# Fewer one-hot-picked steps in both recurrent layers, with the source-row loads cut to match

A Trainium2 kernel in raw Bass, reviewed for correctness before it was run.

## The reference

~~~python
import numpy as np
import jax
import jax.numpy as jnp
def _softmax(x, axis=-1):
    return jax.nn.softmax(x, axis=axis)
def _gelu(x):
    return jax.nn.gelu(x, approximate=True)
def _silu(x):
    return jax.nn.silu(x)
def _sigmoid(x):
    return jax.nn.sigmoid(x)
def _layernorm(x, axis=-1, eps=1e-05):
    m = jnp.mean(x, axis=axis, keepdims=True)
    v = jnp.var(x, axis=axis, keepdims=True)
    return (x - m) / jnp.sqrt(v + eps)
def _scatter_add(tgt, idx, src, axis=0):
    return tgt.at[idx].add(src)
def _segment_sum(src, seg, n):
    return jax.ops.segment_sum(src, seg, n)
kernel_name = 'mk_gnn_resnorm_d2_gnn_r64_6af5fe'
def setup_inputs(seed: int=0):
    np.random.seed(seed)
    _w = jnp.asarray
    def _rec_inputs():
        import jax
        import jax.numpy as jnp
        _gk = jax.random.key(seed)
        x = -0.0002928 + 1 * jax.random.normal(jax.random.fold_in(_gk, 1), (512, 128), jnp.float32)
        _s = jax.random.randint(jax.random.fold_in(_gk, 2), (8192,), 0, 512, jnp.int32)
        _d = jax.random.randint(jax.random.fold_in(_gk, 3), (8192,), 0, 512, jnp.int32)
        _loop = jnp.arange(512, dtype=jnp.int32)
        src = jnp.concatenate([_s, _d, _loop])
        dst = jnp.concatenate([_d, _s, _loop])
        _o = jnp.argsort(dst, stable=True)
        src = src[_o]
        dst = dst[_o]
        edge_type_3 = jax.random.randint(jax.random.fold_in(_gk, 13), (16896,), 0, 3, jnp.int32)
        edge_weight = jax.random.uniform(jax.random.fold_in(_gk, 14), (16896,), jnp.float32, 0.0, 0.999998)
        return (x, src, dst, edge_type_3, edge_weight)
    x, src, dst, edge_type_3, edge_weight = _rec_inputs()
    def _L0_gnn_setup():
        import jax, jax.numpy as jnp
        import numpy as np
        N = 512
        D = 16
        C = 128
        H = 128
        def _lstm_last(seq, wih, whh, bih, bhh):
            n = seq.shape[1]
            h0 = jnp.zeros((n, wih.shape[0] // 4), seq.dtype)
            b = bih + bhh
            def step(carry, x_t):
                h, c = carry
                g = x_t @ wih.T + h @ whh.T + b
                i, f, gg, o = jnp.split(g, 4, axis=-1)
                c = jax.nn.sigmoid(f) * c + jax.nn.sigmoid(i) * jnp.tanh(gg)
                h = jax.nn.sigmoid(o) * jnp.tanh(c)
                return ((h, c), None)
            (h, _), _ = jax.lax.scan(step, (h0, h0), seq)
            return h
        def _sage_conv(x, src, wih, whh, bih, bhh, wl, bl, wr):
            n, c = x.shape
            d = src.shape[0] // n
            msgs = x[src].reshape(n, d, c)
            aggr = _lstm_last(jnp.swapaxes(msgs, 0, 1), wih, whh, bih, bhh)
            return aggr @ wl.T + bl + x @ wr.T
        key = jax.random.key(seed)
        ks = jax.random.split(key, 20)
        x = jax.random.normal(ks[0], (N, C), dtype=jnp.float32)
        src = jax.random.randint(ks[1], (N * D,), 0, N, dtype=jnp.int32)
        dst = jnp.repeat(jnp.arange(N, dtype=jnp.int32), D)
        edge_index = jnp.stack([src, dst])
        s = 1.0 / np.sqrt(C)
        def mat(k, o, i):
            return jax.random.uniform(k, (o, i), jnp.float32, -s, s)
        def vec(k, o):
            return jax.random.uniform(k, (o,), jnp.float32, -s, s)
        inp = {'x': x, 'edge_index': edge_index}
        for k0, base in [(2, 'conv1'), (10, 'conv2')]:
            inp[f'{base}_wih'] = mat(ks[k0 + 0], 4 * C, C)
            inp[f'{base}_whh'] = mat(ks[k0 + 1], 4 * C, C)
            inp[f'{base}_bih'] = vec(ks[k0 + 2], 4 * C)
            inp[f'{base}_bhh'] = vec(ks[k0 + 3], 4 * C)
            inp[f'{base}_wl'] = mat(ks[k0 + 4], H, C)
            inp[f'{base}_bl'] = vec(ks[k0 + 5], H)
            inp[f'{base}_wr'] = mat(ks[k0 + 6], H, C)
        return inp
    _L0_gnn_all = _L0_gnn_setup()
    _L0_gnn_in = {k: v for k, v in _L0_gnn_all.items() if k in ('conv1_wih', 'conv1_whh', 'conv1_bih', 'conv1_bhh', 'conv1_wl', 'conv1_bl', 'conv1_wr', 'conv2_wih', 'conv2_whh', 'conv2_bih', 'conv2_bhh', 'conv2_wl', 'conv2_bl', 'conv2_wr')}
    del _L0_gnn_all
    def _L1_gnn_setup():
        import jax, jax.numpy as jnp
        import numpy as np
        N_NODES = 50000
        N_EDGES = 12500
        IN_FEATS = 128
        OUT_FEATS = 128
        N_REL = 3
        key = jax.random.key(seed)
        k1, k2, k3, k4, k5, k6 = jax.random.split(key, 6)
        feature = jax.random.normal(k1, (N_NODES, IN_FEATS), dtype=jnp.float32)
        bound = float(np.sqrt(6.0 / IN_FEATS))
        weight = jax.random.uniform(k2, (N_REL, IN_FEATS, OUT_FEATS), dtype=jnp.float32, minval=-bound, maxval=bound)
        norm = jax.random.uniform(k3, (N_EDGES,), dtype=jnp.float32)
        src = jax.random.randint(k4, (N_EDGES,), 0, N_NODES)
        dst = jax.random.randint(k5, (N_EDGES,), 0, N_NODES)
        rel_type = jax.random.randint(k6, (N_EDGES,), 0, N_REL)
        return {'feature': feature, 'weight': weight, 'norm': norm, 'src': src, 'dst': dst, 'rel_type': rel_type}
    _L1_gnn_all = _L1_gnn_setup()
    _L1_gnn_in = {k: v for k, v in _L1_gnn_all.items() if k in ('weight',)}
    del _L1_gnn_all
    return {'x': x, 'src': src, 'dst': dst, 'edge_type_3': edge_type_3, 'edge_weight': edge_weight, 'L0_gnn_conv1_wih': _L0_gnn_in['conv1_wih'], 'L0_gnn_conv1_whh': _L0_gnn_in['conv1_whh'], 'L0_gnn_conv1_bih': _L0_gnn_in['conv1_bih'], 'L0_gnn_conv1_bhh': _L0_gnn_in['conv1_bhh'], 'L0_gnn_conv1_wl': _L0_gnn_in['conv1_wl'], 'L0_gnn_conv1_bl': _L0_gnn_in['conv1_bl'], 'L0_gnn_conv1_wr': _L0_gnn_in['conv1_wr'], 'L0_gnn_conv2_wih': _L0_gnn_in['conv2_wih'], 'L0_gnn_conv2_whh': _L0_gnn_in['conv2_whh'], 'L0_gnn_conv2_bih': _L0_gnn_in['conv2_bih'], 'L0_gnn_conv2_bhh': _L0_gnn_in['conv2_bhh'], 'L0_gnn_conv2_wl': _L0_gnn_in['conv2_wl'], 'L0_gnn_conv2_bl': _L0_gnn_in['conv2_bl'], 'L0_gnn_conv2_wr': _L0_gnn_in['conv2_wr'], 'L1_gnn_weight': _L1_gnn_in['weight']}
def reference(x, src, dst, edge_type_3, edge_weight, L0_gnn_conv1_wih, L0_gnn_conv1_whh, L0_gnn_conv1_bih, L0_gnn_conv1_bhh, L0_gnn_conv1_wl, L0_gnn_conv1_bl, L0_gnn_conv1_wr, L0_gnn_conv2_wih, L0_gnn_conv2_whh, L0_gnn_conv2_bih, L0_gnn_conv2_bhh, L0_gnn_conv2_wl, L0_gnn_conv2_bl, L0_gnn_conv2_wr, L1_gnn_weight):
    import jax
    import jax.numpy as jnp
    def _L0_gnn_ref(x, edge_index, conv1_wih, conv1_whh, conv1_bih, conv1_bhh, conv1_wl, conv1_bl, conv1_wr, conv2_wih, conv2_whh, conv2_bih, conv2_bhh, conv2_wl, conv2_bl, conv2_wr):
        import jax, jax.numpy as jnp
        import numpy as np
        N = 512
        D = 16
        C = 128
        H = 128
        def _lstm_last(seq, wih, whh, bih, bhh):
            n = seq.shape[1]
            h0 = jnp.zeros((n, wih.shape[0] // 4), seq.dtype)
            b = bih + bhh
            def step(carry, x_t):
                h, c = carry
                g = x_t @ wih.T + h @ whh.T + b
                i, f, gg, o = jnp.split(g, 4, axis=-1)
                c = jax.nn.sigmoid(f) * c + jax.nn.sigmoid(i) * jnp.tanh(gg)
                h = jax.nn.sigmoid(o) * jnp.tanh(c)
                return ((h, c), None)
            (h, _), _ = jax.lax.scan(step, (h0, h0), seq)
            return h
        def _sage_conv(x, src, wih, whh, bih, bhh, wl, bl, wr):
            n, c = x.shape
            d = src.shape[0] // n
            msgs = x[src].reshape(n, d, c)
            aggr = _lstm_last(jnp.swapaxes(msgs, 0, 1), wih, whh, bih, bhh)
            return aggr @ wl.T + bl + x @ wr.T
        src = edge_index[0]
        h = _sage_conv(x, src, conv1_wih, conv1_whh, conv1_bih, conv1_bhh, conv1_wl, conv1_bl, conv1_wr)
        h = jax.nn.relu(h)
        out = _sage_conv(h, src, conv2_wih, conv2_whh, conv2_bih, conv2_bhh, conv2_wl, conv2_bl, conv2_wr)
        return out
    def _L1_gnn_ref(feature, weight, norm, src, dst, rel_type):
        import jax, jax.numpy as jnp
        import numpy as np
        N_NODES = 50000
        N_EDGES = 12500
        IN_FEATS = 128
        OUT_FEATS = 128
        N_REL = 3
        hr = jnp.einsum('ni,rio->rno', feature, weight)
        msg = hr[rel_type, src] * norm[:, None]
        h = jax.ops.segment_sum(msg, dst, num_segments=feature.shape[0])
        return jax.nn.relu(h)
    edge_index = jnp.stack([src, dst])
    x = _layernorm(x + _L0_gnn_ref(x, edge_index, L0_gnn_conv1_wih, L0_gnn_conv1_whh, L0_gnn_conv1_bih, L0_gnn_conv1_bhh, L0_gnn_conv1_wl, L0_gnn_conv1_bl, L0_gnn_conv1_wr, L0_gnn_conv2_wih, L0_gnn_conv2_whh, L0_gnn_conv2_bih, L0_gnn_conv2_bhh, L0_gnn_conv2_wl, L0_gnn_conv2_bl, L0_gnn_conv2_wr), axis=-1)
    x = _layernorm(x + _L1_gnn_ref(x, L1_gnn_weight, edge_weight, src, dst, edge_type_3), axis=-1)
    return x
_drawn_inputs = setup_inputs
def setup_inputs(seed=0):
    import zlib
    import numpy as np
    out = dict(_drawn_inputs(seed))
    spreads = {}
    factors = {'L0_gnn_conv1_whh': 7.393, 'L0_gnn_conv1_bih': 4.515, 'L0_gnn_conv1_bhh': 4.999}
    for name, (base, spread) in spreads.items():
        noise = np.random.default_rng([zlib.crc32(name.encode()), seed]).standard_normal(out[name].shape)
        drawn = base * np.exp(spread * noise) if base else spread * noise
        out[name] = jnp.asarray(drawn.astype(out[name].dtype))
    for name, factor in factors.items():
        out[name] = (out[name] * factor).astype(out[name].dtype)
    return out
~~~

## The kernel before

This version passed the check below.

Parts that the change does not touch are left out, as marked.

~~~python
from contextlib import ExitStack
import numpy as np
import concourse.bass as bass
from concourse import mybir
F32 = mybir.dt.float32
F16 = mybir.dt.float16
I32 = mybir.dt.int32
ACT = mybir.ActivationFunctionType
ALU = mybir.AluOpType
P = 128
H_SCALE = 2.0 ** 8
W_SCALE = 2.0 ** 7
G_SCALE = H_SCALE * W_SCALE
X_SCALE = 2.0 ** 4
WX_SCALE = G_SCALE / X_SCALE
EPS = 1e-5
LO = 32
WARM = 18
STEPS = 33
MODES = ("XXP" + "GGGP" * 6 + "G" * 6, "PPP" + "GGGP" * 6 + "G" * 6)
GATE_I, GATE_F, GATE_G, GATE_O = range(4)
BANKS = ((GATE_I, GATE_F), (GATE_G, GATE_O))
def build_program(nc, x, src, rel, turned_x, direct_rows, step_columns, src_cols, rel_cols, dst_cols, norm_cols,
                  bias_columns, bias_rows, turned_wih, turned_whh, turned_lin, bl, rgcn_w, out):
    N, C = x.shape
    E = src.shape[0]
    T = E // N
    NR = rgcn_w.shape[0]
    K = N // P
    G = 4 * C
    HN = N // 2
    DEEP, XDEEP = 5, 2
    def steps_of(modes):
        return [(l, t) for l in range(2) for t in range(T) if MODES[l][t] in modes]
    by_rows, by_x, from_x = steps_of("G"), steps_of("X"), steps_of("XP")
    fetched = steps_of("GX")
    by_pick = steps_of("P")
    PICKED = sorted({t for _, t in by_pick}, key=lambda t: (t < 2, t))
    tabled = [l for l in range(2) if "G" in MODES[l]]
    SLOTS = DEEP * K if by_rows else 12
    def of_x(l, t):
        return MODES[l][t] in "XP"
    def x_turn(l, t):
        return from_x.index((l, t))
    def x_slot(l, t, k):
        return by_x.index((l, t)) % XDEEP * K + k
    def x_fills(l, t):
        return by_x.index((l, t)) // XDEEP + 1
    def row_slot(l, t, k):
        return by_rows.index((l, t)) % DEEP * K + k
    def row_fills(l, t):
        return by_rows.index((l, t)) // DEEP + 1
    TILES = E // P
    NM = 12
    GR = NM // 2
    BLOCKS = TILES // NM + 1
    SIZES = (GR,) + (NM,) * (BLOCKS - 2) + (TILES - GR - NM * (BLOCKS - 2),)
    ENDS = ((0, GR),) + ((0, GR, NM),) * (BLOCKS - 2) + ((0, 4, 6),)
    PE_TILES = (6, 5, 4, 5, 4, 5, 4, 5, 4, 5, 5, 4)
    NPE, NG = max(PE_TILES), max(size - by_pe for size, by_pe in zip(SIZES, PE_TILES))
    FIRST = tuple(sum(SIZES[:c]) for c in range(BLOCKS))
    PE_FIRST = tuple(sum(PE_TILES[:c]) for c in range(BLOCKS + 1))
    PT = PE_FIRST[BLOCKS]
    GT = TILES - PT
    PICK_BLOCKS = (0, 5, 9, BLOCKS)
    PICK_PIECES = (3, 4, 1)
    AHEAD = 4
    EDGES_UNDER_WAY = 2
    assert C == P and len(PE_TILES) == BLOCKS and N == G and NM <= SLOTS and T == STEPS
    assert MODES[1][:2] == "PP" and MODES[0][:2] == "XX" and 2 in PICKED
    gate_table = [nc.dram_tensor(f"gate_table{l}", (N, G), F32, kind="Internal").ap() for l in range(2)]
    msg_table = nc.dram_tensor("msg_table", (N, NR * C), F32, kind="Internal").ap()
    msg_rows = msg_table.rearrange("n (r c) -> (n r) c", c=C)
    code_table = nc.dram_tensor("code_table", (PT, P), F16, kind="Internal").ap()
    with ExitStack() as ctx:
        early, recurrent_only = ctx.enter_context(ExitStack()), ctx.enter_context(ExitStack())
        def sb_early(name, shape, dt):
            return early.enter_context(nc.sbuf_tensor(name, shape, dt))
        def sb_recurrent(name, shape, dt):
            return recurrent_only.enter_context(nc.sbuf_tensor(name, shape, dt))
        def sb(name, shape, dt):
            return ctx.enter_context(nc.sbuf_tensor(name, shape, dt))
        def sem(name):
            return ctx.enter_context(nc.semaphore(name))
        def pair(name):
            return [sem(f"{name}_{h}") for h in range(2)]
        gates = ctx.enter_context(nc.psum_tensor("gates", [P, 2, 2, 2 * HN], F32))
        work = ctx.enter_context(nc.psum_tensor("work", [P, 4, 512], F32))
        gate_bank = [gates[:, b // 2, b % 2, :] for b in range(4)]
        table_bank = [[gate_bank[2], gate_bank[3], work[:, 2, :], work[:, 3, :]],
                      [gate_bank[0], gate_bank[1], gate_bank[2], work[:, 2, :]]]
        row_bank = [work[:, 0, :], work[:, 1, :]]
        sage_bank = [work[:, 2, 0:HN], work[:, 1, 0:HN]]
        x_bank = [gate_bank[3][:, 0:HN], work[:, 3, 0:HN]]
        pick_pair = {(1, 1): (gate_bank[3], work[:, 3, :])}
        sum_bank = [work[:, b, 0:HN] for b in (3, 2)]
        o_bank = [work[:, b, 0:HN] for b in (2, 3)]
        turned_bank = [work[:, b, 0:HN] for b in (1, 0)]
        whhT = [sb_early(f"whhT{l}", [P, G], F32) for l in range(2)]
        lin_in = sb_early("lin_in", [P, 4, C], F32)
        src_direct = sb_early("src_direct", [P, len(PICKED), N], I32)
        bias_in = sb_early("bias_in", [2, 2, G], F32)
        early.close()
        pick_onehot = [sb("pick_onehot0", [P, K, PE_FIRST[PICK_BLOCKS[1]] * P], F16)]
        msg_hi = sb("msg_hi", [P, AHEAD, GR, C], F16)
        wih_hi = [sb_recurrent(f"wih_hi{l}", [P, G], F16) for l in (1, 0)][::-1]
        wih_lo = [sb_recurrent(f"wih_lo{l}", [P, G], F16) for l in range(2)]
        src_onehot = sb_recurrent("src_onehot", [P, len(PICKED), K, N], F16)
        x_hi = sb_recurrent("x_hi", [P, K, C], F16)
        x_lo = sb_recurrent("x_lo", [P, K, C], F16)
        xg_hi = sb_recurrent("xg_hi", [P, 2, N], F16)
        xg_lo = sb_recurrent("xg_lo", [P, 2, N], F16)
        act_g = sb_recurrent("act_g", [P, 2, HN], F32)
        act_if = sb_recurrent("act_if", [P, 2, 2 * HN], F32)
        act_o = sb_recurrent("act_o", [P, 2, HN], F32)
        tanh_c = sb_recurrent("tanh_c", [P, 2, HN], F32)
        prod_ig = sb_recurrent("prod_ig", [P, 2, HN], F32)
        prod_fc = sb_recurrent("prod_fc", [P, 2, HN], F32)
        cell = sb_recurrent("cell", [P, 2, HN], F32)
        recurrent_only.close()
        last_onehot = sb("pick_onehot2", [P, K, (PT - PE_FIRST[PICK_BLOCKS[2]]) * P], F16)
        msg_lo = sb("msg_lo", [P, AHEAD, GR, C], F16)
        edge_rows = sb("edge_rows", [P, 2, NG, C], F32)
        msg_full = sb("msg_full", [P, 2, GR, C], F32)
        table2_sb = sb("table2_sb", [P, K, NR * C], F32)
        picked = sb("picked", [P, 2, NPE * P], F16)
        x2 = sb("x2", [P, K, C], F32)
        yT = sb("yT", [P, N], F32)
        aggT = sb("aggT", [P, N], F32)
        x2_hi = sb("x2_hi", [P, K, C], F16)
        x2_lo = sb("x2_lo", [P, K, C], F16)
        result = sb("result", [P, K, C], F32)
        kept_free = sb("kept_free", [P, 9216 // 4], F32)
        x_nodes = sb("x_nodes", [P, K, C], F32)
        pick_onehot += [sb("pick_onehot1", [P, K, (PE_FIRST[PICK_BLOCKS[2]] - PE_FIRST[PICK_BLOCKS[1]]) * P], F16), last_onehot]
        bias_parts = sb("bias_parts", [P, 2, G], F16)
        bias_in_cols = sb("bias_in_cols", [P, 2, 2, 4], F32)
        bias_cols = sb("bias_cols", [P, 2, 4], F32)
        bl1_col = sb("bl1_col", [P, 1], F32)
        bl2_col = sb("bl2_col", [P, 1], F32)
        bl2_rows = sb("bl2_rows", [P, C], F32)
        rgcn_sb = sb("rgcn_sb", [P, NR, C], F32)
        src_steps = sb("src_steps", [P, T, K], I32)
        src_edges = sb("src_edges", [P, GT], I32)
        rel_edges = sb("rel_edges", [P, GT], I32)
        msg_index = sb("msg_index", [P, GT], I32)
        src_tiles = sb("src_tiles", [PT, P], I32)
        rel_picked = sb("rel_picked", [P, PT], I32)
        norm_scaled = sb("norm_scaled", [P, PT], F32)
        pick_scale = sb("pick_scale", [P, NR, PT], F32)
        code_tiles = sb("code_tiles", [PT, P], F16)
        dst_edges = sb("dst_edges", [P, TILES], I32)
        norm_edges = sb("norm_edges", [P, TILES], F32)
        dst_f = sb("dst_f", [P, TILES], F32)
        ident = sb("ident", [P, P], F32)
        mean_of_rows = sb("mean_of_rows", [P, P], F32)
        ones16 = sb("ones16", [P, P], F16)
        zeros16 = sb("zeros16", [P, 512], F16)
        node_iota_i = sb("node_iota_i", [P, N], I32)
        node_iota = sb("node_iota", [P, N], F16)
        block_iota_i = sb("block_iota_i", [P, K], I32)
        block_iota = sb("block_iota", [P, K], F32)
        xT = sb("xT", [P, N], F32)
        xT_biased = sb("xT_biased", [P, N], F32)
        rgcn_centred = sb("rgcn_centred", [P, NR * C], F32)
        wihT = [sb(f"wihT{l}", [P, G], F32) for l in range(2)]
        whh_hi = [sb(f"whh_hi{l}", [P, G], F16) for l in range(2)]
        whh_lo = [sb(f"whh_lo{l}", [P, G], F16) for l in range(2)]
        linT = sb("linT", [P, 4, C], F32)
        rows = sb("rows", [P, SLOTS, G], F32)
        table_sb = rows[:, 0:K, :]
        h_full = sb("h_full", [P, 2, HN], F32)
        h_hi = sb("h_hi", [P, 2, HN], F16)
        h_lo = sb("h_lo", [P, 2, HN], F16)
        h1T = sb("h1T", [P, N], F32)
        pause = sb("pause", [P, 256], F32)
        stats = sb("stats", [P, K, 6], F32)
        mean_var = sb("mean_var", [P, K, 2], F32)
        eps_col = sb("eps_col", [P, 1], F32)
        std = sb("std", [P, K], F32)
# ... lines 181 to 219 left out
        xg_lo_ready = sem("xg_lo_ready")
        whh_hi_ready = sem("whh_hi_ready")
        whh_lo_ready = sem("whh_lo_ready")
        lin_ready = sem("lin_ready")
        warm_ready = sem("warm_ready")
        projected = sem("projected")
        table_taken = pair("table_taken")
        table_stored = sem("table_stored")
        x_landed = [sem(f"x_landed{s}") for s in range(XDEEP * K)]
        landed = [sem(f"landed{s}") for s in range(DEEP * K)]
        gates0 = pair("gates0")
        gates1 = pair("gates1")
        gates_o = pair("gates_o")
        if_ready = pair("if_ready")
        g_ready = pair("g_ready")
        o_ready = pair("o_ready")
        ig_ready = pair("ig_ready")
        c_ready = pair("c_ready")
        tanh_ready = pair("tanh_ready")
        h_hi_ready = pair("h_hi_ready")
        h_full_ready = pair("h_full_ready")
        h_lo_ready = pair("h_lo_ready")
        sage_done = sem("sage_done")
        h1T_ready = sem("h1T_ready")
        ln = sem("ln")
        ln_std = sem("ln_std")
        x2_ready = sem("x2_ready")
        residual_ready = sem("residual_ready")
        mean_ready = sem("mean_ready")
        centred_ready = sem("centred_ready")
        turned_sum_done = sem("turned_sum_done")
        yT_ready = pair("yT_ready")
        msg_projected = sem("msg_projected")
        msg_taken = pair("msg_taken")
        msg_stored = sem("msg_stored")
        x2_hi_ready = sem("x2_hi_ready")
        x2_lo_ready = sem("x2_lo_ready")
        rgcn_hi_ready = sem("rgcn_hi_ready")
        rgcn_lo_ready = sem("rgcn_lo_ready")
        scales_ready = sem("scales_ready")
        x2_picked = sem("x2_picked")
        picked_taken = sem("picked_taken")
        multiplied = sem("multiplied")
        first_relation = sem("first_relation")
        second_relation = sem("second_relation")
        relations_added = sem("relations_added")
        edge_rows_in = [[sem(f"edge_rows_in{b}_{n}") for n in range(NG)] for b in range(2)]
        pick_onehot_ready = sem("pick_onehot_ready")
        msg_free = sem("msg_free")
        rows_taken = sem("rows_taken")
        msg_hi_ready = sem("msg_hi_ready")
        msg_lo_ready = sem("msg_lo_ready")
        onehot_ready = sem("onehot_ready")
        aggT_ready = sem("aggT_ready")
        agg_turned = sem("agg_turned")
        result_ready = sem("result_ready")
        result_stored = sem("result_stored")
        def tiles_of(c):
            return [(True, n) for n in range(PE_TILES[c])] + [(False, n) for n in range(SIZES[c] - PE_TILES[c])]
        def pool_first(c):
            return FIRST[c] - PE_FIRST[c]
        def edge_column(c, m):
            by_pe, n = tiles_of(c)[m]
            column = PE_FIRST[c] + n if by_pe else PT + pool_first(c) + n
            return slice(column, column + 1)
        def slot_fills(c, n):
            return sum(SIZES[b] - PE_TILES[b] > n for b in range(c % 2, c + 1, 2))
        def pick_region(c):
            region = sum(c >= b for b in PICK_BLOCKS[1:])
            return region, PE_FIRST[c] - PE_FIRST[PICK_BLOCKS[region]]
        def pick_parts(c):
            half = (PE_TILES[c] + 1) // 2
            return (0, half), (half, PE_TILES[c])
        product_bank = [gate_bank[0], gate_bank[1], work[:, 0, :], work[:, 2, :], work[:, 3, :], gate_bank[2]]
        def product_banks(c):
            return product_bank if c + 1 < BLOCKS else [*product_bank[:3], gate_bank[2]]
        def relation(c, n, r):
            return product_banks(c)[n][:, r * C:(r + 1) * C]
        def groups():
            return [(k, *group) for k, group in enumerate((c, first, end) for c, ends in enumerate(ENDS)
                                                          for first, end in zip(ends, ends[1:]))]
        def apart(t):
            return 3 <= t < T - 1
        def gate_place(t, h, gate):
            if gate == GATE_O and apart(t):
                return o_bank[h]
            b, q = divmod(sum(BANKS, ()).index(gate), 2)
            return gates[:, h, b, q * HN:(q + 1) * HN]
        def steps_apart(l, t):
            return sum(apart(u) for u in range(T)) * l + sum(apart(u) for u in range(t + 1))
        def table_owner(k):
            return 0 if k in (0, 3) else 1
        def picked_to(l, t, part):
            return pick_pair.get((l, t), (work[:, 0, :], work[:, 1, :]))[part]
        def landing(l, t, k):
            if MODES[l][t] == "X":
                return x_landed[x_slot(l, t, k)], 16 * x_fills(l, t)
            return landed[row_slot(l, t, k)], 16 * row_fills(l, t)
        def steps_done(l, t):
            return l * T + t + 1
        def store_half(engine, h):
            engine.wait_ge(result_ready, 2 * (h + 1))
            engine.dma_start(out[h * HN:(h + 1) * HN, :].rearrange("(k p) c -> p k c", p=P),
                             result[:, 2 * h:2 * (h + 1), :]).then_inc(result_stored, 16)
        block = ctx.enter_context(nc.Block())
        @block.sync
        def _(sp):
            def store_chunk(l, k):
                sp.wait_ge(table_taken[table_owner(k)], tabled.index(l) * (K // 2) + k // 2 + 1)
                sp.dma_start(gate_table[l][k * P:(k + 1) * P, :], table_sb[:, k, :]).then_inc(table_stored, 16)
            def load_rows(e):
                if e > 0:
                    sp.wait_ge(src_rows_loaded, 16 * e)
                sp.dma_start(src_direct[:, e, :], direct_rows[e, :].partition_broadcast(P)).then_inc(src_rows_loaded, 16)
            def behind_step(t):
                sp.wait_ge(h_full_ready[0], t + 1)
            sp.dma_start(src_steps[:, 0:2, :], step_columns[:, 0:2, :]).then_inc(src_first_loaded, 16)
            if tabled:
                sp.dma_start(bias_in[:, :, :], bias_rows).then_inc(bias_loaded, 16)
            sp.dma_start(bias_in_cols[:, :, :, :], bias_columns).then_inc(cols_loaded, 16)
            sp.dma_start(whhT[0][:, :], turned_whh[0]).then_inc(whh_loaded[0], 16)
            sp.dma_start(src_steps[:, 2:, :], step_columns[:, 2:, :]).then_inc(src_loaded, 16)
            load_rows(0)
            if 0 in tabled:
                for k in range(K):
                    store_chunk(0, k)
                sp.wait_ge(table_stored, 16 * K)
            else:
                sp.wait_ge(rows_turned, 4)
                sp.dma_start(xT[:, :], turned_x).then_inc(x_loaded, 16)
            load_rows(1)
            behind_step(1)
            sp.dma_start(src_tiles[:, :], src[0:PT * P].rearrange("(t p) -> t p", p=P)).then_inc(edges_loaded, 16)
            sp.dma_start(rel_picked[:, :], rel_cols[:, 0:PT]).then_inc(edges_loaded, 16)
            sp.dma_start(src_edges[:, :], src_cols[:, PT:]).then_inc(edges_loaded, 16)
            behind_step(2)
            sp.dma_start(rel_edges[:, :], rel_cols[:, PT:]).then_inc(edges_loaded, 16)
            sp.dma_start(dst_edges[:, :], dst_cols).then_inc(edges_loaded, 16)
            sp.dma_start(norm_edges[:, :], norm_cols).then_inc(edges_loaded, 16)
            behind_step(3)
            sp.dma_start(lin_in[:, :, :], turned_lin).then_inc(lin_loaded, 16)
            behind_step(4)
            load_rows(2)
            sp.wait_ge(code_computed, 1)
            sp.dma_start(code_table, code_tiles[:, :]).then_inc(code_stored, 16)
            behind_step(5)
            sp.dma_start(bl1_col[:, :], bl[0].rearrange("(p a) -> p a", a=1)).then_inc(bl_loaded, 16)
            sp.dma_start(bl2_col[:, :], bl[1].rearrange("(p a) -> p a", a=1)).then_inc(bl_loaded, 16)
            sp.dma_start(bl2_rows[:, :], bl[1].partition_broadcast(P)).then_inc(bl_loaded, 16)
            behind_step(6)
            sp.dma_start(wihT[1][:, :], turned_wih[1]).then_inc(wih_loaded[1], 16)
            behind_step(7)
            sp.dma_start(whhT[1][:, :], turned_whh[1]).then_inc(whh_loaded[1], 16)
            behind_step(8)
            load_rows(3)
            behind_step(9)
            sp.dma_start(rgcn_sb[:, :, :], rgcn_w.rearrange("r i o -> i r o")).then_inc(rgcn_loaded, 16)
            sp.wait_ge(code_stored, 16)
            for c in range(BLOCKS):
                behind_step(10 + 2 * c if c < 10 else 20 + c)
                if c in (1, 3, 5, 7, 8):
                    load_rows((1, 3, 5, 7, 8).index(c) + 4)
                sp.dma_start(code[:, PE_FIRST[c] * P:PE_FIRST[c + 1] * P],
                             code_table[PE_FIRST[c]:PE_FIRST[c + 1], :].rearrange("t p -> (t p)").partition_broadcast(P)
                             ).then_inc(code_loaded, 16)
            if 1 in tabled:
                for k in range(K):
                    store_chunk(1, k)
            for k in range(K):
                sp.wait_ge(msg_taken[k % 2], k // 2 + 1)
                sp.dma_start(msg_table[k * P:(k + 1) * P, :], table2_sb[:, k, :]).then_inc(msg_stored, 16)
            store_half(sp, 0)
            sp.wait_ge(result_stored, 32)
        @block.gpsimd
        def _(pool):
            pool.memset(ident[:, :], 0.0).then_inc(ident_ready, 1)
            pool.wait_ge(ident_ready, 1)
            pool.affine_select(out=ident[:, :], in_=ident[:, :], compare_op=ALU.not_equal, fill=1.0, base=0,
                               pattern=[[-1, P]], channel_multiplier=1).then_inc(ident_ready, 1)
            pool.iota(node_iota_i[:, :], pattern=[[1, N]], base=0, channel_multiplier=0).then_inc(iota_ready, 1)
            pool.iota(block_iota_i[:, :], pattern=[[P, K]], base=0, channel_multiplier=1).then_inc(iota_ready, 1)
            pool.wait_ge(iota_ready, 2)
            pool.tensor_copy(block_iota[:, :], block_iota_i[:, :]).then_inc(iota_ready, 1)
            pool.memset(eps_col[:, :], EPS).then_inc(eps_ready, 1)
            pool.wait_ge(src_first_loaded, 16)
            for l, t in fetched:
                if (l, t) == (0, 2):
                    pool.wait_ge(src_loaded, 16)
                by_x_row = MODES[l][t] == "X"
                if by_x_row:
                    turn = by_x.index((l, t))
                    if turn >= XDEEP:
                        pool.wait_ge(rows_turned, 2 * (turn - XDEEP + 1))
                else:
                    turn = by_rows.index((l, t))
                    if turn == 0 or by_rows[turn - 1][0] != l:
                        pool.wait_ge(table_stored, 16 * K * (tabled.index(l) + 1))
                    if turn >= DEEP:
                        pool.wait_ge(gates1[1], steps_done(*by_rows[turn - DEEP]))
                for k in range(K):
                    target, table = ((x_rows[:, x_slot(l, t, k), :], x) if by_x_row
                                     else (rows[:, row_slot(l, t, k), :], gate_table[l]))
                    if not by_x_row:
                        pool.memset(pause[:, :], 0.0).then_inc(paused, 1)
                        pool.wait_ge(paused, by_rows.index((l, t)) * K + k + 1)
                    pool.indirect_dma_start(target, None, table, bass.IndirectOffsetOnAxis(src_steps[:, t, k:k + 1], axis=0)
                                            ).then_inc(landing(l, t, k)[0], 16)
            pool.wait_ge(edge_ready, 2)
            pool.wait_ge(msg_stored, 16 * K)
            asked = [(c, n) for c in range(BLOCKS) for n in range(SIZES[c] - PE_TILES[c])]
            for c in range(BLOCKS):
                for n in range(SIZES[c] - PE_TILES[c]):
                    if c >= 3:
                        pool.wait_ge(rows_taken, pool_first(c - 2) + min(n + 1, SIZES[c - 2] - PE_TILES[c - 2]))
                    if pool_first(c) + n >= EDGES_UNDER_WAY:
                        landed, tile = asked[pool_first(c) + n - EDGES_UNDER_WAY]
                        pool.wait_ge(edge_rows_in[landed % 2][tile], 16 * slot_fills(landed, tile))
                    pool.indirect_dma_start(
                        edge_rows[:, c % 2, n, :], None, msg_rows,
                        bass.IndirectOffsetOnAxis(msg_index[:, pool_first(c) + n:pool_first(c) + n + 1], axis=0)
                        ).then_inc(edge_rows_in[c % 2][n], 16)
        @block.scalar
        def _(act):
            act.dma_start(wihT[0][:, :], turned_wih[0]).then_inc(wih_loaded[0], 16)
            if 0 in tabled:
                act.dma_start(xT[:, :], turned_x).then_inc(x_loaded, 16)
            act.dma_start(x_nodes[:, :, :], x.rearrange("(k p) c -> p k c", p=P)).then_inc(nodes_loaded, 16)
            act.preload_act_table(ACT.Sigmoid)
            def high_of_wih(l):
                act.wait_ge(wih_loaded[l], 16)
                act.activation(wih_hi[l][:, :], wihT[l][:, :], ACT.Copy, scale=WX_SCALE).then_inc(wih_hi_ready, 1)
            def high_of_x(half, nodes):
                act.activation(x_hi[:, half, :].rearrange("p k c -> p (k c)"), nodes, ACT.Copy, scale=X_SCALE
                               ).then_inc(x_hi_ready, 1)
            def take_x(l, t):
                i = x_turn(l, t)
                if MODES[l][t] == "X":
                    act.wait_ge(rows_turned, 2 * (by_x.index((l, t)) + 1))
                    act.activation(xg_hi[:, i % 2, :], row_bank[i % 2], ACT.Copy, scale=X_SCALE).then_inc(xg_hi_ready, 2)
                else:
                    act.wait_ge(x_gathered[0], by_pick.index((l, t)) + 1)
                    act.activation(xg_hi[:, i % 2, :], picked_to(l, t, 0), ACT.Copy).then_inc(xg_hi_ready, 2)
            def take_half(h):
                act.wait_ge(rows_turned, h + 1)
                act.activation(xg_hi[:, 0, h * HN:(h + 1) * HN], row_bank[h][:, 0:HN], ACT.Copy,
                               scale=X_SCALE).then_inc(xg_hi_ready, 1)
            def table_part(l, k):
                act.wait_ge(projected, tabled.index(l) * K + k + 1)
                act.activation(table_sb[:, k, :], table_bank[l][k], ACT.Copy, scale=G_SCALE).then_inc(table_taken[0], 1)
            high_of_wih(0)
            if 0 in tabled:
                table_part(0, 0)
            act.wait_ge(nodes_loaded, 16)
            high_of_x(slice(0, K), x_nodes[:, :, :].rearrange("p k c -> p (k c)"))
            act.wait_ge(whh_loaded[0], 16)
            act.activation(whh_hi[0][:, :], whhT[0][:, :], ACT.Copy, scale=W_SCALE).then_inc(whh_hi_ready, 1)
            if 0 in tabled:
                table_part(0, 3)
            take_half(0)
            take_half(1)
            def tanh_of_cell(h, counted):
                act.wait_ge(c_ready[h], counted)
                act.activation(tanh_c[:, h, :], cell[:, h, :], ACT.Tanh).then_inc(tanh_ready[h], 1)
            def high_of_h(h, counted):
                act.wait_ge(h_full_ready[h], counted)
                act.activation(h_hi[:, h, :], h_full[:, h, :], ACT.Copy).then_inc(h_hi_ready[h], 1)
            def gates_i_f(h, counted):
                act.wait_ge(gates0[h], counted)
                act.activation(act_if[:, h, :], gates[:, h, 0, :], ACT.Sigmoid, scale=1 / G_SCALE).then_inc(if_ready[h], 1)
            def biased_i_f(l, h, counted, wanted):
                act.wait_ge(gates0[h], counted)
                for gate in wanted:
                    ins = act.activation(act_if[:, h, gate * HN:(gate + 1) * HN], gates[:, h, 0, gate * HN:(gate + 1) * HN],
                                         ACT.Sigmoid, scale=1 / G_SCALE, bias=bias_cols[:, l, gate:gate + 1])
                ins.then_inc(if_ready[h], 1)
            def gate_g(h, counted, bias):
                act.wait_ge(gates1[h], counted)
                act.activation(act_g[:, h, :], gates[:, h, 1, 0:HN], ACT.Tanh, scale=1 / G_SCALE, bias=bias
                               ).then_inc(g_ready[h], 1)
            def gate_o(l, t, h, bias):
                if apart(t):
                    act.wait_ge(gates_o[h], steps_apart(l, t))
                act.activation(act_o[:, h, :], gate_place(t, h, GATE_O), ACT.Sigmoid, scale=1 / G_SCALE, bias=bias
                               ).then_inc(o_ready[h], 1)
            act.wait_ge(cols_ready, 1)
            for l in range(2):
                for t in range(T):
                    now = l * T + t + 1
                    bias_g, bias_o = ([bias_cols[:, l, gate:gate + 1] if of_x(l, t) else 0.0 for h in range(2)]
                                      for gate in (GATE_G, GATE_O))
                    if 0 < t < T - 1 and of_x(l, t + 1):
                        take_x(l, t + 1)
                    if l == 0 and 6 <= t < 10:
                        act.wait_ge(lin_loaded, 16)
                        act.activation(linT[:, t - 6, :], lin_in[:, t - 6, :], ACT.Copy,
                                       scale=(1 / H_SCALE, 1.0)[t % 2]).then_inc(lin_ready, 1)
                    if l == 0 and t == 12:
                        high_of_wih(1)
                    if l == 1 and t == 2:
                        act.activation(rgcn_hi[:, :], rgcn_sb[:, :, :].rearrange("p r c -> p (r c)"), ACT.Copy,
                                       scale=W_SCALE).then_inc(rgcn_hi_ready, 1)
                    def i_f(h):
                        if of_x(l, t):
                            biased_i_f(l, h, now, (GATE_I, GATE_F) if t > 0 else (GATE_I,))
                        else:
                            gates_i_f(h, now)
                    i_f(0)
                    gate_g(0, now, bias_g[0])
                    gate_o(l, t, 0, bias_o[0])
                    if t == 0:
                        tanh_of_cell(0, now)
                        if l == 0:
                            i_f(1)
                            high_of_h(0, now)
                        else:
                            high_of_h(0, now)
                            i_f(1)
                        gate_g(1, now, bias_g[1])
                        if l == 0:
                            take_x(0, 1)
                        gate_o(l, t, 1, bias_o[1])
                    else:
# ... lines 542 to 632 left out
        def _(dve):
# ... lines 634 to 650 left out
            def take_x(l, t):
                i = x_turn(l, t)
                if MODES[l][t] == "X":
                    dve.wait_ge(xg_hi_ready, 2 * (i + 1))
                    dve.scalar_tensor_tensor(xg_lo[:, i % 2, :], row_bank[i % 2], X_SCALE, xg_hi[:, i % 2, :],
                                             op0=ALU.mult, op1=ALU.subtract).then_inc(xg_lo_ready, 2)
                else:
                    dve.wait_ge(x_gathered[1], by_pick.index((l, t)) + 1)
                    dve.tensor_copy(xg_lo[:, i % 2, :], picked_to(l, t, 1)).then_inc(xg_lo_ready, 2)
            def take_half(h):
# ... lines 661 to 676 left out
            def low_of_bias(l):
                dve.wait_ge(bias_ready, 2 * tabled.index(l) + 1)
                dve.tensor_tensor(bias_parts[LO:LO + 2, l, :], bias_in[:, l, :], bias_parts[0:2, l, :],
                                  ALU.subtract).then_inc(bias_ready, 1)
# ... lines 681 to 689 left out
            def table_part(l, k):
                dve.wait_ge(projected, tabled.index(l) * K + k + 1)
                dve.tensor_scalar(table_sb[:, k, :], table_bank[l][k], G_SCALE, None, op0=ALU.mult).then_inc(table_taken[1], 1)
            dve.wait_ge(cols_loaded, 16)
# ... lines 694 to 759 left out
            def beside_first_layer(t):
# ... lines 761 to 781 left out
                elif t in (19, 20, 22, 32):
                    dve.wait_ge(nodes_loaded, 16)
                    k = (19, 20, 22, 32).index(t)
                    dve.tensor_tensor(x_nodes[:, k, :], x_nodes[:, k, :], bl2_rows[:, :], ALU.add
                                      ).then_inc(residual_ready, 1)
# ... lines 787 to 804 left out
            for l in range(2):
# ... lines 806 to 817 left out
                for t in range(1, T):
                    now, step = l * T + t + 1, l * (T - 1) + t
                    spare = [s for s in range(8, T) if s != 12]
                    if l == 1 and t in spare[:K * PICK_PIECES[1]]:
                        build_pick(1, spare.index(t))
                    if l == 0:
                        beside_first_layer(t)
# ... lines 825 to 942 left out
        def _(pe):
# ... lines 944 to 954 left out
            def gather_x(l, t):
                e = PICKED.index(t)
                pe.wait_ge(onehot_built, e + 1)
                for part, x_part in enumerate((x_hi, x_lo)):
# ... lines 959 to 1014 left out
            for l in range(2):
# ... lines 1016 to 1065 left out
                for t in range(1, T):
# ... lines 1067 to 1069 left out
                    input_second(t, 0)
                    if t + 1 < T and MODES[l][t + 1] == "X":
                        turn_rows(l, t + 1)
                    elif t + 1 < T and MODES[l][t + 1] == "P":
                        gather_x(l, t + 1)
                    input_first(t, 1)
# ... lines 1076 to 1224 left out
_LSTM = ["wih", "whh", "bih", "bhh", "wl", "bl", "wr"]
_INS = (["x", "src", "dst", "edge_type_3", "edge_weight"]
        + [f"L0_gnn_conv{l}_{w}" for l in (1, 2) for w in _LSTM] + ["L1_gnn_weight"])
def lay_out(arrays):
# ... lines 1229 to 1234 left out
    steps = arrays["in_src"].reshape(n, -1)
    laid["direct_rows"] = steps.T[sorted({t for m in MODES for t, c in enumerate(m) if c == "P"}, key=lambda t: (t < 2, t))]
    laid["step_columns"] = steps.reshape(n // P, P, -1).transpose(1, 2, 0)
    biases = [[arrays[f"in_L0_gnn_conv{l}_{w}"].reshape(4, P) for w in ("bih", "bhh")] for l in (1, 2)]
# ... lines 1239 to 1243 left out
def kernel(**inputs):
# ... lines 1245 to 1248 left out
    for name in _INS:
        a = np.ascontiguousarray(inputs[name])
        arrays[f"in_{name}"] = a
        aps[name] = nc.dram_tensor(f"in_{name}", a.shape, mybir.dt.from_np(a.dtype), kind="ExternalInput").ap()
    out = nc.dram_tensor("out", inputs["x"].shape, F32, kind="ExternalOutput").ap()
    laid = lay_out(arrays)
    for name, a in laid.items():
        arrays[name] = a
        aps[name] = nc.dram_tensor(name, a.shape, mybir.dt.from_np(a.dtype), kind="ExternalInput").ap()
# ... lines 1258 to 1266 left out
~~~

## The change

The change rebalances how the 33 recurrent steps obtain their input term. A picked step now comes after every five gathered steps instead of after every three, so each layer has four periodic picked steps rather than six. This takes one-hot matmuls off the tensor engine and gives those steps to the indirect row gathers. `PICKED` falls from nine entries to seven, and the sync queue loads only the source rows that are still needed.

~~~diff
--- before.py
+++ after.py
@@ -16,9 +16,9 @@
 EPS = 1e-5
 LO = 32
 WARM = 18
 STEPS = 33
-MODES = ("XXP" + "GGGP" * 6 + "G" * 6, "PPP" + "GGGP" * 6 + "G" * 6)
+MODES = ("XXP" + "GGGGGP" * 4 + "G" * 6, "PPP" + "GGGGGP" * 4 + "G" * 6)
 GATE_I, GATE_F, GATE_G, GATE_O = range(4)
 BANKS = ((GATE_I, GATE_F), (GATE_G, GATE_O))
 def build_program(nc, x, src, rel, turned_x, direct_rows, step_columns, src_cols, rel_cols, dst_cols, norm_cols,
                   bias_columns, bias_rows, turned_wih, turned_whh, turned_lin, bl, rgcn_w, out):
@@ -376,10 +376,10 @@
             sp.dma_start(rgcn_sb[:, :, :], rgcn_w.rearrange("r i o -> i r o")).then_inc(rgcn_loaded, 16)
             sp.wait_ge(code_stored, 16)
             for c in range(BLOCKS):
                 behind_step(10 + 2 * c if c < 10 else 20 + c)
-                if c in (1, 3, 5, 7, 8):
-                    load_rows((1, 3, 5, 7, 8).index(c) + 4)
+                if c in (1, 3, 5):
+                    load_rows((1, 3, 5).index(c) + 4)
                 sp.dma_start(code[:, PE_FIRST[c] * P:PE_FIRST[c + 1] * P],
                              code_table[PE_FIRST[c]:PE_FIRST[c + 1], :].rearrange("t p -> (t p)").partition_broadcast(P)
                              ).then_inc(code_loaded, 16)
             if 1 in tabled:
~~~

## The check

The check is the build for the chip, then a run in the instruction-level simulator with its race detector on. The run must end, and the outputs must be finite and agree with the reference within bounds. The ways it can end:

A. it passes
B. a data race: two accesses to the same memory (SBUF, PSUM or DRAM) that nothing orders, a PSUM bank conflict among them
C. a semaphore race: a wait that different increments can meet, or an increment or clear that is not ordered with a wait and can change what the wait sees
D. deadlock or hang: instructions wait on each other for ever, whether the build finds the cycle, the simulator stops, or the run times out
E. NaN or inf turns up in an output or on the way
F. wrong values: finite, but they differ from the reference by more than the check allows
G. a read of memory that was never written or still holds another tile's data, or an access out of bounds
H. the build refuses the kernel: no space, an operand or instruction that the hardware rules do not allow, or a check of the builder such as low-precision accumulation
I. the chip stops the program with an error

## The review, before the run

**Mode strings.** 3 + 6·4 + 6 = 33, so `T == STEPS` holds. Picked steps are 2, 8, 14, 20, 26, plus 0 and 1 of layer 1, so `len(PICKED)` is 7. The other asserts hold.

**Row loads.** Entries 0 to 3 are loaded as before. `c in (1, 3, 5)` adds 4, 5 and 6, behind steps 12, 16 and 20. They are needed for step 26 and for layer 1's steps 0 and 1, so they arrive early. `sp.wait_ge(src_rows_loaded, 16 * e)` keeps the loads serial. The DVE code that builds the one-hots is not shown. A fixed count of nine there would index past `src_direct` or wait for ever.

**Gather ring.** There are now 26 gathered steps per layer. Layer 1 starts at turn 26, slots 4–7. Its first gather waits for `table_stored` at 128, so `table_sb` in slots 0–3 is safe. Refills still wait on `gates1[1]` for turn − 5. Runs of five or more G steps already existed in the tail. `paused` and `landed` targets come from `by_rows`.

**Picked input.** `x_turn` for (1,0) moves from 9 to 7, the same parity, so the `xg` slots agree. `x_gathered` and `xg_hi_ready` targets are derived from lists. The gather before step 14 stays at trip 13, and the last picked step stays at 26.

**Early overlay.** `src_direct` shrinks from 18432 to 14336 bytes, so `bias_in` moves to 20480–24576, under `pick_onehot0` instead of `msg_hi`. `low_of_bias` runs on DVE behind `bias_ready` and feeds the layer-1 table. This is safe provided the last `pick_onehot0` pieces come after it.

**Late overlay, the place that deserves the least trust.** `src_onehot` shrinks by 8192 bytes, and every later `sb_recurrent` buffer slides down by that much. The buffers allocated after `recurrent_only.close()` do not move.

Before the change, recurrent storage ended at 94208. The post buffers ended at 84992, and 84992 + 9216 = 94208 exactly. Most of `act_o` and all of `tanh_c`, `prod_ig`, `prod_fc` and `cell` lay under the pad. Recurrent storage now ends at 86016. `x_nodes` still starts at 94208 and is safe, but the pairings change:

- `table2_sb` 65536–71680 now covers `xg_hi`, `xg_lo` and `act_g`. It is written after the message projection, so this looks ordered.
- `x2` 74752–76800 covers part of `act_if[1]` and `act_o[0]`. It follows the normalisation, which makes it likely safe.
- `yT` 76800–78848: half 0 is exactly `act_o[:, 1, :]` (76800–77824), and half 1 is `tanh_c[:, 0, :]`. Before, half 0 lay on the idle `xg_lo` slot 1.
- `aggT`, `x2_hi`, `x2_lo` and `result` come much later.

The `yT` half 0 pairing is the danger. In the last step, `act_o[:, 1, :]` is read by DVE when it forms the second half of `h_full`. `yT` half 0 needs only the first half of the final state. `turned_bank` and `yT_ready = pair("yT_ready")` are per half, which suggests half 0 is evacuated early.

If ACT copies half 0 after its last tanh, or DVE does so before the second `h_full`, nothing orders that write with the use of `act_o[:, 1, :]`. The Trainium skill's architecture overview says that engines run in parallel and synchronise only through semaphores. The write is safe only if something orders it after the second `h_full`, for example if the tensor engine waits for both halves first. Those lines are hidden, so this suspicion stays open.

**Numerics.** Both input routes already existed and carry comparable precision. A finite mismatch would most likely come from the same overlap.

**Space.** No allocation grows and the semaphore count is unchanged.

Chances: A 36%, B 41%, C 2%, D 7%, E 1%, F 4%, G 3%, H 5%, I 1%.

Forecast: B

## The result

The version failed with a data race.

~~~text
RaceCondition: Single-core race (core 0)
WRITE(yT) without proper synchronization with prior op READ(act_o) which is DVE instruction #819, but this WRITE is only synchronized with DVE instructions through #818.
Prior Instruction I-5022 : DVE TensorScalarPtr wait:S[tanh_ready_1]>=66 out=[dt.float32@h_full_set+256:[[512, 128], [1, 256]]] in=[dt.float32@act_o_set+256:[[512, 128], [1, 256]], 256, dt.float32@tanh_c_set+256:[[512, 128], [1, 256]]] op0=AluOpType.mult reverse0=False op1=AluOpType.mult reverse1=False apply_transpose=False is_tensor_scalar_addr=False is_scalar_tensor_tensor=True is_tensor_tensor_scan=False negate_second_output=False  update:S[h_full_ready_1]++1
Current Instruction I-2905 : ACT Activation wait:S[turned_sum_done]>=1 out=[dt.float32@yT_set:[[512, 128], [1, 256]]] in=[dt.float32@work_set+512:[[2048, 128], [1, 256]], 0, 1, 0] func=ActivationFunctionType.Copy  update:S[yT_ready_0]++1
~~~

## The repair

A later version passed the same check. Against the failing version:

~~~diff
--- before.py
+++ after.py
@@ -99,19 +99,19 @@
         whhT = [sb_early(f"whhT{l}", [P, G], F32) for l in range(2)]
         lin_in = sb_early("lin_in", [P, 4, C], F32)
         src_direct = sb_early("src_direct", [P, len(PICKED), N], I32)
         bias_in = sb_early("bias_in", [2, 2, G], F32)
         early.close()
         pick_onehot = [sb("pick_onehot0", [P, K, PE_FIRST[PICK_BLOCKS[1]] * P], F16)]
         msg_hi = sb("msg_hi", [P, AHEAD, GR, C], F16)
         wih_hi = [sb_recurrent(f"wih_hi{l}", [P, G], F16) for l in (1, 0)][::-1]
         wih_lo = [sb_recurrent(f"wih_lo{l}", [P, G], F16) for l in range(2)]
-        src_onehot = sb_recurrent("src_onehot", [P, len(PICKED), K, N], F16)
+        src_onehot = sb_recurrent("src_onehot", [P, 9, K, N], F16)
         x_hi = sb_recurrent("x_hi", [P, K, C], F16)
         x_lo = sb_recurrent("x_lo", [P, K, C], F16)
         xg_hi = sb_recurrent("xg_hi", [P, 2, N], F16)
         xg_lo = sb_recurrent("xg_lo", [P, 2, N], F16)
         act_g = sb_recurrent("act_g", [P, 2, HN], F32)
         act_if = sb_recurrent("act_if", [P, 2, 2 * HN], F32)
         act_o = sb_recurrent("act_o", [P, 2, HN], F32)
         tanh_c = sb_recurrent("tanh_c", [P, 2, HN], F32)
         prod_ig = sb_recurrent("prod_ig", [P, 2, HN], F32)
~~~

## Why

**The fault.** It lies in the SBUF layout, through a size the diff does not name. `src_onehot = sb_recurrent("src_onehot", [P, len(PICKED), K, N], F16)` takes its size from `PICKED`. The new `MODES` cuts `len(PICKED)` from 9 to 7, so the buffer shrinks from 36864 to 28672 bytes per partition. Every `sb_recurrent` buffer allocated after it slides down by 8192 bytes. The buffers from `last_onehot` to `kept_free`, allocated after `recurrent_only.close()`, share that space and stay where they were.

**The addresses, in bytes per partition:**

| Buffer | Before | After the change |
|---|---|---|
| `act_o` | 83968–86016 | 75776–77824 |
| `act_o[:, 1, :]` | 84992–86016 | 76800–77824 |
| `yT` | 76800–78848 | 76800–78848 |
| first half of `yT` | 76800–77824 | 76800–77824 |

After the change, the first half of `yT` is exactly the second half of `act_o`. Before it, those bytes were slot 1 of `xg_lo`.

**The order of events.** The tool's prior instruction is a DVE multiply. It waits `tanh_ready_1>=66`, reads `act_o_set+256` and `tanh_c_set+256`, and writes `h_full_set+256`. With `now = l * T + t + 1`, 66 means `l` = 1 and `t` = 32, the last step of the second layer, second half.

The current instruction is an ACT copy of `work_set+512` into the start of `yT`. That source is `work[:, 1, 0:HN]`, which is `turned_bank[0]`. The only wait printed on it is `turned_sum_done>=1`.

The tool finds this write ordered behind DVE instructions through #818 only, and the read is #819. So the copy of half 0 never waits for the last use of half 1's output gate. While the two buffers were apart, no such wait was needed.

**The repair.** One line does all the work: `src_onehot` is allocated with a fixed 9 instead of `len(PICKED)`. That restores every later recurrent address. `act_o[:, 1, :]` returns to 84992–86016, under `kept_free`, which by its name is a pad.

This removes the overlap itself, so it cures the reported race. It adds no ordering between the two instructions. The price is 8192 bytes of unused one-hot storage per partition, and the layout still depends on a number now written by hand.

`MODES` and the `load_rows` change stay as they were. The later version passed with both, so neither the new schedule nor the shorter load list was wrong in itself.

`src_direct` also stays at `len(PICKED)`. Hence `bias_in` remains at 20480–24576 under `pick_onehot0`, and the passing run shows no fault from this shift.

**What is not settled.** The tool message names one race and does not say whether there are others. The second half of `yT` lay on `tanh_c[:, 0, :]`. `picked` and `x2` lay over parts of `act_if`, and `x2` also over `act_o[:, 0, :]`. Whether any of these pairs would have raced too is not known, because the repair moves all of them back.

An alternative is to keep the smaller buffer and make the copy into `yT` wait for `h_full_ready[1]` at 66. That is not run, and it might only uncover the next pair.

## On a chip

The fault could do harm on a chip: ACT and DVE have separate instruction streams, and no semaphore holds the write to `yT` until DVE has read `act_o`. If the copy came first, the second half of the final `h_full` would be formed from `yT` data, giving wrong values; nothing shown says that the chip would report it. This rests on the tool message and on the Trainium skill's architecture overview, which calls unsynchronised access to the same memory a real hazard; how often the timing would let it happen is not shown.

## The review in hindsight

The forecast was right, in letter and in place. The deciding step was to lay out both overlays in bytes and list the new pairings, which gave, for `yT`, "half 0 is exactly `act_o[:, 1, :]` (76800–77824)". The review then used the per-half `yT_ready` to argue that ACT could copy half 0 while DVE still needed half 1's gate, and the tool reported exactly that.

There are two small flaws. "Most of `act_o`" lay under the pad is wrong: half of it did (84992–86016), and `act_o[:, 0, :]` lay under `result`. The list of pairings also leaves out `picked` (71680–74752), which came to cover most of `act_if`, and `msg_full` (59392–65536), which came to cover `x_hi` and `x_lo`. Neither changes the conclusion.

The 36% left on a pass reflects the ordering lines around the copy into `yT`, which are left out above.

## What to carry to other kernels

When a buffer's size comes from a list or a schedule, a change to that list's length can move the buffers allocated after it. If the storage is shared between phases, recompute both sets of addresses and list each new overlapping pair. For every pair, name what puts the old buffer's last access, read or write, before the new buffer's first write. An order that was enough for the old pairing, such as a wait on one half only, need not be enough for the new one.
